# Layer-norm preamble rebalanced across Vector, Scalar and GpSimd: normalisation, fp16 value/remainder split, counter clearing and weight-scale setup

A Trainium2 kernel in raw Bass, reviewed for correctness before it was run.

## The reference

~~~python
import numpy as np
import jax
import jax.numpy as jnp
def _softmax(x, axis=-1):
    return jax.nn.softmax(x, axis=axis)
def _gelu(x):
    return jax.nn.gelu(x, approximate=True)
def _silu(x):
    return jax.nn.silu(x)
def _sigmoid(x):
    return jax.nn.sigmoid(x)
def _layernorm(x, axis=-1, eps=1e-05):
    m = jnp.mean(x, axis=axis, keepdims=True)
    v = jnp.var(x, axis=axis, keepdims=True)
    return (x - m) / jnp.sqrt(v + eps)
def _scatter_add(tgt, idx, src, axis=0):
    return tgt.at[idx].add(src)
def _segment_sum(src, seg, n):
    return jax.ops.segment_sum(src, seg, n)
kernel_name = 'mk_adj_preln_d1_adj_r2_ccc0b9'
def setup_inputs(seed: int=0):
    np.random.seed(seed)
    _w = jnp.asarray
    def _rec_inputs():
        import jax
        import jax.numpy as jnp
        _gk = jax.random.key(seed)
        x = -0.0002928 + 1 * jax.random.normal(jax.random.fold_in(_gk, 1), (8192, 256), jnp.float32)
        _a = jax.random.bernoulli(jax.random.fold_in(_gk, 2), 0.00195312, (8192, 8192))
        _a = jnp.logical_or(_a, jnp.eye(8192, dtype=bool))
        _af = _a.astype(jnp.float32)
        adj = _af
        return (x, adj)
    x, adj = _rec_inputs()
    def _L0_gnn_setup():
        import jax, jax.numpy as jnp
        import numpy as np
        N = 4096
        F_IN = 256
        F_OUT = 256
        DENSITY = 0.01
        key = jax.random.key(seed)
        k_x, k_adj, k_w, k_b = jax.random.split(key, 4)
        input_features = jax.random.normal(k_x, (N, F_IN), dtype=jnp.float32)
        adj = (jax.random.uniform(k_adj, (N, N)) < DENSITY).astype(jnp.float32)
        idx = jnp.arange(N)
        adj = adj.at[idx, idx].set(1.0)
        W = jax.random.normal(k_w, (F_IN, F_OUT), dtype=jnp.float32) / np.sqrt(F_IN)
        b = jax.random.normal(k_b, (F_OUT,), dtype=jnp.float32) * 0.01
        return {'input_features': input_features, 'adj': adj, 'W': W, 'b': b}
    _L0_gnn_all = _L0_gnn_setup()
    _L0_gnn_in = {k: v for k, v in _L0_gnn_all.items() if k in ('W', 'b')}
    del _L0_gnn_all
    return {'x': x, 'adj': adj, 'L0_gnn_W': _L0_gnn_in['W'], 'L0_gnn_b': _L0_gnn_in['b']}
def reference(x, adj, L0_gnn_W, L0_gnn_b):
    import jax
    import jax.numpy as jnp
    def _L0_gnn_ref(input_features, adj, W, b):
        import jax, jax.numpy as jnp
        import numpy as np
        N = 4096
        F_IN = 256
        F_OUT = 256
        DENSITY = 0.01
        A = (adj != 0).astype(input_features.dtype)
        hidden = input_features @ W + b
        deg = jnp.sum(A, axis=0)
        return A @ hidden / deg[:, None]
    h = jnp.maximum(_layernorm(x, axis=-1), 0.0)
    x = x + _L0_gnn_ref(h, adj, L0_gnn_W, L0_gnn_b)
    return x
_drawn_inputs = setup_inputs
def setup_inputs(seed=0):
    import zlib
    import numpy as np
    out = dict(_drawn_inputs(seed))
    spreads = {}
    factors = {'L0_gnn_b': 6.034}
    for name, (base, spread) in spreads.items():
        noise = np.random.default_rng([zlib.crc32(name.encode()), seed]).standard_normal(out[name].shape)
        drawn = base * np.exp(spread * noise) if base else spread * noise
        out[name] = jnp.asarray(drawn.astype(out[name].dtype))
    for name, factor in factors.items():
        out[name] = (out[name] * factor).astype(out[name].dtype)
    return out
~~~

## The kernel before

This version passed the check below.

~~~python
from contextlib import ExitStack
import numpy as np
import concourse.bass as bass
from concourse import mybir
FP32 = mybir.dt.float32
FP16 = mybir.dt.float16
FP8 = mybir.dt.float8e5
I32 = mybir.dt.int32
U32 = mybir.dt.uint32
U16 = mybir.dt.uint16
U8 = mybir.dt.uint8
ALU = mybir.AluOpType
ACT = mybir.ActivationFunctionType
AX = mybir.AxisListType
P = 128
QUADS = 4
QP = P // QUADS
MASK_INT = 4
MASK_FP8 = 2.0 ** -14
LN_EPS = 1e-5
FP16_TOP = 2.0 ** 14
def gnn_kernel(nc, x, adj, w, b, out):
    N, F = x.shape
    TILES = N // P
    QUARTER = N // QUADS
    CHUNKS = 4
    RUN = QUARTER // CHUNKS
    BLOCKS = RUN // P
    LANES = 4
    GROUPS = N // P
    CG = GROUPS // CHUNKS
    PAIRS = GROUPS // 2
    CP = PAIRS // CHUNKS
    FH = F // P
    SLOTS = 2 * CHUNKS
    BODIES = TILES // 2
    SEG = 4
    SEGS = BODIES // SEG
    assert 2 * SEG * QUADS * MASK_INT < 256
    XB = 4
    BATCHES = TILES // XB
    ADJ_X = 2 * CHUNKS
    NB = GROUPS // LANES
    UNITS = [(0, 1), (1, 1), (2, 2), (4, 4), (8, 4), (12, 4)]
    assert UNITS[-1][0] + UNITS[-1][1] == NB
    UP = [(2 * b0, 2 * (b0 + nb)) for b0, nb in UNITS]
    ctx = ExitStack()
    with ctx:
        def sb(name, shape, dt):
            return ctx.enter_context(nc.sbuf_tensor(name, shape, dt))
        def pb(name):
            return ctx.enter_context(nc.psum_tensor(name, [P, 512], FP32))
        def sem(name):
            return ctx.enter_context(nc.semaphore(name))
        h_parts = sb("h_parts", [P, GROUPS, 2 * F], FP16)
        acc = sb("acc", [P, TILES * F], FP32)
        xs = acc[:, :].rearrange("p (g f) -> p g f", f=F)
        adj_in = sb("adj_in", [P, CHUNKS, 4 * RUN], FP32)
        mask = sb("mask", [P, 2, 4 * RUN], U8)
        maskT = sb("maskT", [P, SLOTS, 4 * RUN], FP8)
        counts = sb("counts", [P, CHUNKS, 4 * RUN], U8)
        spare = sb("spare", [P, CHUNKS * 2 * RUN // 4], FP32)
        half = spare[:, :].bitcast(U8).rearrange("p (k n) -> p k n", k=CHUNKS)
        col_sum = sb("col_sum", [P, QUARTER], FP16)
        rel = spare[:, :].rearrange("p (u g f) -> p u g f", u=2, g=2)
        hs = maskT[:, SLOTS - 3:SLOTS, :].bitcast(FP32)
        low = sb("low", [P, 2, F], FP32)
        w_sb = sb("w_sb", [P, FH, F], FP32)
        b_all = sb("b_all", [P, F], FP32)
        b_col = sb("b_col", [P, FH], FP32)
        w_top = sb("w_top", [P, FH], FP32)
        bound = sb("bound", [P, FH], FP32)
        pow2 = sb("pow2", [P, FH], FP32)
        scale = sb("scale", [P, FH], FP32)
        unscale_all = sb("unscale_all", [P, F], FP32)
        ident = sb("ident", [P, P], FP32)
        ones = sb("ones", [P, P], FP32)
        diag = low[:, :, :].rearrange("p i (h m) -> p i h m", h=FH)
        quad = sb("quad", [P, QUADS], FP16)
        stats = sb("stats", [P, CG, 6], FP32)
        mv = sb("mv", [P, GROUPS, 2], FP32)
        veps = sb("veps", [P, GROUPS], FP32)
        rvar = sb("rvar", [P, GROUPS], FP32)
        root = sb("root", [P, GROUPS], FP32)
        newt = sb("newt", [P, 2, CG], FP32)
        rstd = sb("rstd", [P, GROUPS], FP32)
        rdeg = sb("rdeg", [P, TILES], FP32)
        deg_q = sb("deg_q", [P, TILES], FP32)
        ps_x = [pb("ps_x0"), pb("ps_x1")]
        ps_h = [pb("ps_h0"), pb("ps_h1")]
        ps_y = [pb("ps_y0"), pb("ps_y1")]
        ps_m = pb("ps_m")
        s_adj = [sem(f"adj_loaded{c}") for c in range(CHUNKS)]
        s_x = [sem(f"x_loaded{n}") for n in range(len(UNITS))]
        s_w = sem("w_loaded")
        s_bias = sem("bias_loaded")
        s_const = sem("constants_made")
        s_ident = sem("ident_zeroed")
        s_wT = sem("w_transposed")
        s_scale_step = sem("scale_step")
        s_bcast = sem("scales_broadcast")
        s_ws = sem("weights_scaled")
        s_ln = sem("layernorm_step")
        s_rvar = sem("inverse_variance_ready")
        s_root = sem("root_ready")
        s_rstd = sem("rstd_ready")
        s_xn = sem("pair_normalized")
        s_xT = sem("pair_transposed")
        s_relu = sem("pair_relu_done")
        s_hid = sem("pair_hidden_in_psum")
        s_hs = sem("pair_hidden_in_sbuf")
        s_hi = sem("pair_value_written")
        s_lo = sem("pair_remainder_written")
        s_mask = sem("mask_made")
        s_maskT = sem("mask_transposed")
        s_count = sem("counts_added")
        s_flush = sem("flush_step")
        s_zero = sem("counts_zeroed")
        s_used = sem("maskT_used")
        s_low = sem("low_copied")
        s_acc = sem("tile_added")
        s_unscaled = sem("tile_unscaled")
        s_sums = sem("column_sums_ready")
        s_deg = sem("degrees_in_psum")
        s_rdeg = sem("degree_step")
        s_xl = [sem(f"x_again{n}") for n in range(BATCHES)]
        s_fin = sem("batch_final")
        s_out = sem("out_stored")
        block = ctx.enter_context(nc.Block())
        adj_v = adj.rearrange("(t c r) (q k n) -> q k r t c n", c=4, r=QP, q=QUADS, k=CHUNKS)
        x_v = x.rearrange("(q b w l) f -> q w b (l f)", q=QUADS, w=QP, l=LANES)
        xs_v = acc[:, :].rearrange("p (b n) -> p b n", n=LANES * F)
        x_rows = x.rearrange("(t p) f -> p t f", p=P)
        out_rows = out.rearrange("(t p) f -> p t f", p=P)
        def x_again(n):
            if n < ADJ_X:
                at = adj_in[:, n // 2, :][:, (n % 2) * XB * F:(n % 2 + 1) * XB * F]
            elif n < ADJ_X + 2:
                at = counts[:, 2 * (n - ADJ_X):2 * (n - ADJ_X) + 2, :].bitcast(FP32).rearrange("p k n -> p (k n)")
            elif n == ADJ_X + 2:
                at = mask[:, :, :].bitcast(FP32).rearrange("p k n -> p (k n)")
            elif n == ADJ_X + 3:
                at = spare[:, :]
            elif n < ADJ_X + 6:
                at = maskT[:, 2 * (n - ADJ_X - 4):2 * (n - ADJ_X - 4) + 2, :].bitcast(FP32)\
                    .rearrange("p k n -> p (k n)")
            else:
                return x_again(n - ADJ_X - 6)
            return at.rearrange("p (t f) -> p t f", f=F)
        def stationary(slot, blk, lane):
            return maskT[:, slot, :].rearrange("p (b m l) -> p b m l", b=BLOCKS, l=LANES)[:, blk, :, lane]
        @block.sync
        def _(sp):
            def load_adj(tile, chunk):
                for q in range(QUADS):
                    sp.dma_start(adj_in[QP * q:QP * q + QP, chunk, :].rearrange("r (c n) -> r c n", c=4),
                                 adj_v[q, chunk, :, bass.ds(tile, 1), :, :].rearrange("r t c n -> r (t c) n"))\
                      .then_inc(s_adj[chunk], 16)
            for n, (b0, nb) in enumerate(UNITS):
                for q in range(QUADS):
                    sp.dma_start(xs_v[QP * q:QP * q + QP, b0:b0 + nb, :],
                                 x_v[q, :, b0:b0 + nb, :]).then_inc(s_x[n], 16)
                if n >= 3:
                    load_adj(0, n - 3)
            load_adj(0, CHUNKS - 1)
            with sp.Fori(1, TILES) as tile:
                for k in range(CHUNKS):
                    sp.wait_ge(s_mask, tile * CHUNKS + (k + 1 - CHUNKS))
                    load_adj(tile, k)
            def load_x(n):
                sp.dma_start(x_again(n), x_rows[:, XB * n:XB * (n + 1), :]).then_inc(s_xl[n], 16)
            for n in range(ADJ_X):
                if n % 2 == 0:
                    sp.wait_ge(s_mask, (TILES - 1) * CHUNKS + n // 2 + 1)
                load_x(n)
            sp.wait_ge(s_sums, 1)
            for n in range(ADJ_X, ADJ_X + 4):
                load_x(n)
            for n in range(BATCHES):
                if n in (1, 2):
                    sp.wait_ge(s_used, (TILES - 2) * CHUNKS + 2 * n)
                    load_x(ADJ_X + 3 + n)
                sp.wait_ge(s_fin, n + 1)
                sp.dma_start(out_rows[:, XB * n:XB * (n + 1), :],
                             xs[:, XB * n:XB * (n + 1), :]).then_inc(s_out, 16)
                if n + ADJ_X + 6 < BATCHES:
                    load_x(n + ADJ_X + 6)
            sp.wait_ge(s_out, 16 * BATCHES)
        @block.gpsimd
        def _(pool):
            nc.gpsimd.memset(ident[:, :], 0.0).then_inc(s_ident, 1)
            pool.wait_ge(s_ident, 1)
            nc.gpsimd.affine_select(out=ident[:, :], in_=ident[:, :], compare_op=ALU.not_equal, fill=1.0,
                                    base=0, pattern=[[-1, P]], channel_multiplier=1).then_inc(s_const, 1)
            nc.gpsimd.memset(ones[:, :], 1.0).then_inc(s_const, 1)
            def remainder(u):
                pool.wait_ge(s_hi, u + 1)
                nc.gpsimd.tensor_tensor(
                    h_parts[:, 2 * u:2 * u + 2, F:2 * F],
                    hs[:, u % 3, :].rearrange("p (g f) -> p g f", g=2),
                    h_parts[:, 2 * u:2 * u + 2, 0:F], ALU.subtract).then_inc(s_lo, 1)
            for u in range(PAIRS):
                remainder(u)
            with pool.Fori(0, TILES) as tile:
                pool.wait_ge(s_acc, tile + 1)
                nc.gpsimd.tensor_tensor(acc[:, bass.ds(tile * F, F)], acc[:, bass.ds(tile * F, F)],
                                        unscale_all[:, :], ALU.mult).then_inc(s_unscaled, 1)
        @block.scalar
        def _(act):
            act.dma_start(w_sb[:, :, :], w.rearrange("(h p) f -> p h f", p=P)).then_inc(s_w, 16)
            act.dma_start(b_all[:, :], b.rearrange("(o f) -> o f", o=1).broadcast_to([P, F]))\
               .then_inc(s_bias, 16)
            act.dma_start(b_col[:, :], b.rearrange("(h p) -> p h", p=P),
                          allow_slow_non_contiguous=True).then_inc(s_bias, 16)
            def value(u):
                act.wait_ge(s_hs, u + 1)
                nc.scalar.activation(h_parts[:, 2 * u:2 * u + 2, 0:F],
                                     hs[:, u % 3, :].rearrange("p (g f) -> p g f", g=2),
                                     ACT.Copy).then_inc(s_hi, 1)
            def take_root(n):
                b0, nb = UNITS[n]
                at = slice(LANES * b0, LANES * (b0 + nb))
                act.wait_ge(s_rvar, n + 1)
                nc.scalar.activation(root[:, at], rvar[:, at], ACT.Sqrt).then_inc(s_root, 1)
            take_root(0)
            for n, (u0, u1) in enumerate(UP):
                if n + 1 < len(UP):
                    take_root(n + 1)
                for u in range(u0, u1):
                    act.wait_ge(s_xT, u + 1)
                    if u >= 2:
                        act.wait_ge(s_hid, u - 1)
                    nc.scalar.activation(rel[:, u % 2, :, :], ps_x[u % 2][:, :].rearrange("p (g f) -> p g f", g=2),
                                         ACT.Relu).then_inc(s_relu, 1)
                    if u > 0:
                        value(u - 1)
            value(PAIRS - 1)
            def copy_low(tile, bank, first):
                act.wait_ge(s_used, tile * CHUNKS + CHUNKS)
                if not first:
                    act.wait_ge(s_acc, tile - 1)
                nc.scalar.activation(low[:, bank, :], ps_y[bank][:, F:2 * F], ACT.Copy).then_inc(s_low, 1)
            for bank in range(2):
                copy_low(bank, bank, True)
            with act.Fori(1, BODIES) as body:
                for bank in range(2):
                    copy_low(body * 2 + bank, bank, False)
        @block.vector
        def _(dve):
            nc.vector.memset(quad[:, :], 0.0).then_inc(s_scale_step, 1)
            dve.wait_ge(s_scale_step, 1)
            for q in range(QUADS):
                nc.vector.memset(quad[QP * q:QP * (q + 1), q:q + 1], 1.0)
            scale_steps = [1]
            def scale_step(ins):
                scale_steps[0] += 1
                ins.then_inc(s_scale_step, 1)
                dve.wait_ge(s_scale_step, scale_steps[0])
            dve.wait_ge(s_bias, 32)
            nc.vector.scalar_tensor_tensor(out=bound[:, :], in0=b_col[:, :], scalar=-1.0, in1=b_col[:, :],
                                           op0=ALU.mult, op1=ALU.max)
            dve.wait_ge(s_wT, 1)
            scale_step(nc.vector.tensor_reduce(w_top[:, :], ps_x[0][:, :].rearrange("p (h k) -> p h k", h=FH),
                                               AX.X, ALU.max, apply_absolute_value=True))
            scale_step(nc.vector.scalar_tensor_tensor(out=bound[:, :], in0=w_top[:, :], scalar=float(F),
                                                      in1=bound[:, :], op0=ALU.mult, op1=ALU.add))
            scale_step(nc.vector.tensor_scalar(bound[:, :], bound[:, :], 2.0 ** -100, None, ALU.max))
            scale_step(nc.vector.tensor_scalar(pow2[:, :].bitcast(I32), bound[:, :].bitcast(I32), 0x7F800000, None,
                                               ALU.bitwise_and))
            scale_step(nc.vector.reciprocal(scale[:, :], pow2[:, :]))
            scale_step(nc.vector.tensor_scalar(scale[:, :], scale[:, :], FP16_TOP, None, ALU.mult))
            dve.wait_ge(s_const, 1)
            for h in range(FH):
                nc.vector.tensor_scalar(diag[:, 0, h, :], ident[:, :], scale[:, h:h + 1], None, ALU.mult)
                last = nc.vector.tensor_scalar(diag[:, 1, h, :], ident[:, :], pow2[:, h:h + 1], None, ALU.mult)
            scale_step(last)
            def scale_weights():
                dve.wait_ge(s_bcast, 1)
                for h in range(FH):
                    nc.vector.tensor_tensor(w_sb[:, h, :], w_sb[:, h, :], ps_m[:, 0:F], ALU.mult)
                nc.vector.tensor_tensor(b_all[:, :], b_all[:, :], ps_m[:, 0:F], ALU.mult)
                assert FP16_TOP * MASK_FP8 == 1.0
                nc.vector.tensor_copy(unscale_all[:, :], ps_m[:, F:2 * F]).then_inc(s_ws, 1)
            ln_steps = [0]
            def ln_step(ins):
                ln_steps[0] += 1
                ins.then_inc(s_ln, 1)
                dve.wait_ge(s_ln, ln_steps[0])
            def statistics(g):
                return nc.vector.bn_stats(stats[:, g % CG, :], xs[:, g, :])
            def inverse_deviation(n):
                b0, nb = UNITS[n]
                at = slice(LANES * b0, LANES * (b0 + nb))
                for g in range(LANES * b0, LANES * (b0 + nb)):
                    last = nc.vector.bn_aggr(mv[:, g, :], stats[:, g % CG, :])
                ln_step(last)
                ln_step(nc.vector.tensor_scalar(veps[:, at], mv[:, at, 1], LN_EPS, None, ALU.add))
                nc.vector.reciprocal(rvar[:, at], veps[:, at]).then_inc(s_rvar, 1)
                dve.wait_ge(s_root, n + 1)
                ln_step(nc.vector.tensor_tensor(newt[:, 0, 0:at.stop - at.start], root[:, at], root[:, at], ALU.mult))
                ln_step(nc.vector.tensor_tensor(newt[:, 1, 0:at.stop - at.start], newt[:, 0, 0:at.stop - at.start],
                                                veps[:, at], ALU.mult))
                ln_step(nc.vector.tensor_scalar(newt[:, 0, 0:at.stop - at.start], newt[:, 1, 0:at.stop - at.start],
                                                -0.5, 1.5, ALU.mult, ALU.add))
                nc.vector.tensor_tensor(rstd[:, at], root[:, at], newt[:, 0, 0:at.stop - at.start],
                                        ALU.mult).then_inc(s_rstd, 1)
            def normalize(u):
                for g in (2 * u, 2 * u + 1):
                    last = nc.vector.tensor_scalar(xs[:, g, :], xs[:, g, :], mv[:, g, 0:1], rstd[:, g:g + 1],
                                                   ALU.subtract, ALU.mult)
                last.then_inc(s_xn, 1)
            def add_bias(u):
                dve.wait_ge(s_hid, u + 1)
                if u >= 3:
                    dve.wait_ge(s_lo, u - 2)
                nc.vector.tensor_tensor(hs[:, u % 3, :].rearrange("p (g f) -> p g f", g=2),
                                        ps_h[u % 2][:, :].rearrange("p (g f) -> p g f", g=2),
                                        b_all[:, None, :].broadcast_to([P, 2, F]), ALU.add).then_inc(s_hs, 1)
            def make_mask(tile, parity, k, refill):
                n = tile * CHUNKS + k
                m = k % 2
                dve.wait_ge(s_adj[k], tile * (16 * QUADS) + 16 * QUADS)
                nc.vector.tensor_scalar(mask[:, m, :], adj_in[:, k, :], 0.0, float(MASK_INT),
                                        ALU.not_equal, ALU.mult).then_inc(s_mask, 1)
                dve.wait_ge(s_mask, n + 1)
                if refill:
                    dve.wait_ge(s_used, n + 1 - SLOTS)
                nc.vector.transpose(
                    maskT[:, parity * CHUNKS + k, :].bitcast(U32).rearrange("p (b c r) -> p b c r", b=BLOCKS, c=4),
                    mask[:, m, :].bitcast(U32).rearrange("p (c b w) -> p b c w", c=4, b=BLOCKS))\
                  .then_inc(s_maskT, 1)
                nc.vector.tensor_tensor(counts[:, k, :].bitcast(U16), counts[:, k, :].bitcast(U16),
                                        mask[:, m, :].bitcast(U16), ALU.add).then_inc(s_count, 1)
            def add_low(tile, bank):
                dve.wait_ge(s_low, tile + 1)
                nc.vector.tensor_tensor(acc[:, bass.ds(tile * F, F)], ps_y[bank][:, 0:F], low[:, bank, :],
                                        ALU.add).then_inc(s_acc, 1)
            def flush(seg, last):
                c16 = counts[:, :, :].bitcast(U16)
                h16 = half[:, :, :].bitcast(U16)
                dve.wait_ge(s_count, (seg + 1) * (2 * SEG * CHUNKS))
                nc.vector.tensor_tensor(h16, c16[:, :, 0:RUN], c16[:, :, RUN:2 * RUN], ALU.add).then_inc(s_flush, 1)
                dve.wait_ge(s_flush, seg * 3 + 1)
                nc.vector.tensor_tensor(h16[:, :, 0:RUN // 2], h16[:, :, 0:RUN // 2], h16[:, :, RUN // 2:RUN],
                                        ALU.add).then_inc(s_flush, 1)
                if not last:
                    nc.vector.memset(counts[:, :, :].bitcast(U32), 0).then_inc(s_zero, 1)
                dve.wait_ge(s_flush, seg * 3 + 2)
                nc.vector.tensor_tensor(col_sum[:, :].rearrange("p (k n) -> p k n", k=CHUNKS),
                                        col_sum[:, :].rearrange("p (k n) -> p k n", k=CHUNKS),
                                        half[:, :, 0:RUN], ALU.add).then_inc(s_flush, 1)
            def body_steps(body):
                for parity in range(2):
                    for k in range(CHUNKS):
                        make_mask(body * 2 + parity, parity, k, True)
                    add_low(body * 2 + (parity - 2), parity)
            for n in range(2):
                dve.wait_ge(s_x[n], 16 * QUADS)
                for g in range(2 * UP[n][0], 2 * UP[n][1]):
                    last = statistics(g)
                ln_step(last)
                inverse_deviation(n)
                if n == 0:
                    dve.wait_ge(s_rstd, 1)
                    for u in range(*UP[0]):
                        normalize(u)
            scale_weights()
            nc.vector.memset(col_sum[:, :], 0.0)
            nc.vector.memset(counts[:, :, :].bitcast(U32), 0).then_inc(s_zero, 1)
            for n in range(len(UNITS)):
                u0, u1 = UP[n]
                if n + 2 < len(UNITS):
                    dve.wait_ge(s_x[n + 2], 16 * QUADS)
                    ahead = list(range(2 * UP[n + 2][0], 2 * UP[n + 2][1]))
                else:
                    ahead = []
                per = -(-len(ahead) // (u1 - u0))
                coming = list(range(*UP[n + 1])) if n + 1 < len(UNITS) else []
                if coming:
                    dve.wait_ge(s_rstd, n + 2)
                for u in range(u0, u1):
                    for v in coming[(len(coming) * (u - u0)) // (u1 - u0):(len(coming) * (u - u0 + 1)) // (u1 - u0)]:
                        normalize(v)
                    for g in ahead[per * (u - u0):per * (u - u0 + 1)]:
                        last = statistics(g)
                    add_bias(u)
                    if u % CP == CP // 2 and u > CP:
                        make_mask(0, 0, u // CP - 1, False)
                if ahead:
                    ln_step(last)
                    inverse_deviation(n + 2)
            make_mask(0, 0, CHUNKS - 1, False)
            dve.wait_ge(s_lo, PAIRS)
            for k in range(CHUNKS):
                make_mask(1, 1, k, False)
            with dve.Fori(1, SEG) as body:
                body_steps(body)
            flush(0, False)
            with dve.Fori(1, SEGS - 1) as seg:
                with dve.Fori(0, SEG) as r:
                    body_steps(seg * SEG + r)
                flush(seg, False)
            with dve.Fori((SEGS - 1) * SEG, BODIES) as body:
                body_steps(body)
            flush(SEGS - 1, True)
            nc.vector.drain().then_inc(s_sums, 1)
            dve.wait_ge(s_deg, 1)
            nc.vector.tensor_scalar(deg_q[:, :].rearrange("p (q b) -> p b q", q=QUADS),
                                    ps_m[:, 0:TILES].rearrange("p (b q) -> p b q", q=QUADS),
                                    1.0 / MASK_INT, None, ALU.mult).then_inc(s_rdeg, 1)
            dve.wait_ge(s_rdeg, 1)
            nc.vector.reciprocal(rdeg[:, :], deg_q[:, :]).then_inc(s_rdeg, 1)
            dve.wait_ge(s_rdeg, 2)
            for n in range(BATCHES):
                if n == BATCHES - 1:
                    add_low(TILES - 2, 0)
                    add_low(TILES - 1, 1)
                dve.wait_ge(s_xl[n], 16)
                dve.wait_ge(s_unscaled, XB * (n + 1))
                for t in range(XB):
                    tile = XB * n + t
                    last = nc.vector.scalar_tensor_tensor(
                        out=xs[:, tile, :], in0=xs[:, tile, :], scalar=rdeg[:, tile:tile + 1],
                        in1=x_again(n)[:, t, :], op0=ALU.mult, op1=ALU.add)
                last.then_inc(s_fin, 1)
        @block.tensor
        def _(pe):
            pe.wait_ge(s_const, 1)
            pe.wait_ge(s_w, 16)
            for fh in range(FH):
                for kh in range(FH):
                    last = nc.tensor.transpose(ps_x[0][:, (fh * FH + kh) * P:(fh * FH + kh + 1) * P],
                                               w_sb[:, kh, fh * P:(fh + 1) * P], ident[:, :])
            last.then_inc(s_wT, 1)
            pe.wait_ge(s_const, 2)
            pe.wait_ge(s_scale_step, 8)
            for i in range(2):
                for h in range(FH):
                    last = nc.tensor.matmul(ps_m[:, (i * FH + h) * P:(i * FH + h + 1) * P], ones[:, :],
                                            diag[:, i, h, :], start=True, stop=True)
            last.then_inc(s_bcast, 1)
            def transpose_pair(u):
                pe.wait_ge(s_xn, u + 1)
                if u >= 2:
                    pe.wait_ge(s_relu, u - 1)
                for g in range(2):
                    for h in range(FH):
                        last = nc.tensor.transpose(ps_x[u % 2][:, (g * FH + h) * P:(g * FH + h + 1) * P],
                                                   xs[:, 2 * u + g, h * P:(h + 1) * P], ident[:, :])
                last.then_inc(s_xT, 1)
            def multiply_pair(u):
                pe.wait_ge(s_relu, u + 1)
                if u == 0:
                    pe.wait_ge(s_ws, 1)
                if u >= 2:
                    pe.wait_ge(s_hs, u - 1)
                for g in range(2):
                    for h in range(FH):
                        last = nc.tensor.matmul(ps_h[u % 2][:, g * F:(g + 1) * F],
                                                rel[:, u % 2, g, h * P:(h + 1) * P], w_sb[:, h, :],
                                                start=(h == 0), stop=(h == FH - 1))
                last.then_inc(s_hid, 1)
            def hidden(k):
                for u in range(k * CP, (k + 1) * CP):
                    transpose_pair(u)
                    if u > k * CP:
                        multiply_pair(u - 1)
                multiply_pair((k + 1) * CP - 1)
            def multiply_chunk(tile, parity, k, reuse):
                pe.wait_ge(s_maskT, tile * CHUNKS + (k + 1))
                if k == 0 and reuse:
                    pe.wait_ge(s_acc, tile - 1)
                nc.tensor.nop(nofuse=True)
                for blk in range(BLOCKS):
                    for lane in range(LANES):
                        g = (k * BLOCKS + blk) * LANES + lane
                        last = nc.tensor.matmul(ps_y[parity][:, :], stationary(parity * CHUNKS + k, blk, lane),
                                                h_parts[:, g, :], start=(g == 0), stop=(g == GROUPS - 1))
                last.then_inc(s_used, 1)
            hidden(0)
            for k in range(1, CHUNKS):
                hidden(k)
                pe.wait_ge(s_lo, k * CP)
                multiply_chunk(0, 0, k - 1, False)
            pe.wait_ge(s_lo, PAIRS)
            multiply_chunk(0, 0, CHUNKS - 1, False)
            for k in range(CHUNKS):
                multiply_chunk(1, 1, k, False)
            with pe.Fori(1, BODIES - 1) as body:
                for parity in range(2):
                    for k in range(CHUNKS):
                        multiply_chunk(body * 2 + parity, parity, k, True)
            for k in range(CHUNKS):
                if k == CHUNKS - 2:
                    pe.wait_ge(s_sums, 1)
                    for blk in range(QUARTER // P):
                        last = nc.tensor.matmul(ps_m[:, QUADS * blk:QUADS * (blk + 1)],
                                                col_sum[:, blk * P:(blk + 1) * P], quad[:, :],
                                                start=True, stop=True)
                    last.then_inc(s_deg, 1)
                multiply_chunk(TILES - 2, 0, k, True)
            for k in range(CHUNKS):
                multiply_chunk(TILES - 1, 1, k, True)
_INS = ["x", "adj", "L0_gnn_W", "L0_gnn_b"]
def kernel(**inputs):
    import concourse.bacc as bacc
    from concourse.bass_utils import run_bass_kernel_spmd
    nc = bacc.Bacc("TRN2", target_bir_lowering=False, num_devices=1)
    arrays, args = {}, []
    for name in _INS:
        a = np.ascontiguousarray(inputs[name])
        arrays[f"in_{name}_dram"] = a
        args.append(nc.dram_tensor(f"in_{name}_dram", a.shape, mybir.dt.from_np(a.dtype), kind="ExternalInput").ap())
    out = nc.dram_tensor("out_0_dram", inputs["x"].shape, FP32, kind="ExternalOutput").ap()
    gnn_kernel(nc, *args, out)
    r = run_bass_kernel_spmd(nc, [arrays], core_ids=[0])
    return r.results[0]["out_0_dram"]
~~~

## The change

The change takes work off the Vector engine before the main matmul loop. Normalisation becomes a ScalarE `Identity` activation with per-partition `scale=rstd` and `bias=shift`, where `shift` is minus the mean times `rstd`. GpSimd now writes both the fp16 value and its remainder, and clears `counts` and `col_sum`. The weight-bound computation moves behind the first unit's statistics, so the first unit's layer norm no longer waits for the weights.

~~~diff
--- before.py
+++ after.py
@@ -83,8 +83,9 @@
         rvar = sb("rvar", [P, GROUPS], FP32)
         root = sb("root", [P, GROUPS], FP32)
         newt = sb("newt", [P, 2, CG], FP32)
         rstd = sb("rstd", [P, GROUPS], FP32)
+        shift = sb("shift", [P, GROUPS], FP32)
         rdeg = sb("rdeg", [P, TILES], FP32)
         deg_q = sb("deg_q", [P, TILES], FP32)
         ps_x = [pb("ps_x0"), pb("ps_x1")]
         ps_h = [pb("ps_h0"), pb("ps_h1")]
@@ -192,16 +193,19 @@
             pool.wait_ge(s_ident, 1)
             nc.gpsimd.affine_select(out=ident[:, :], in_=ident[:, :], compare_op=ALU.not_equal, fill=1.0,
                                     base=0, pattern=[[-1, P]], channel_multiplier=1).then_inc(s_const, 1)
             nc.gpsimd.memset(ones[:, :], 1.0).then_inc(s_const, 1)
-            def remainder(u):
+            nc.gpsimd.memset(counts[:, :, :].bitcast(U32), 0)
+            nc.gpsimd.memset(col_sum[:, :], 0.0).then_inc(s_zero, 1)
+            def split(u):
+                pair = hs[:, u % 3, :].rearrange("p (g f) -> p g f", g=2)
+                pool.wait_ge(s_hs, u + 1)
+                nc.gpsimd.tensor_copy(h_parts[:, 2 * u:2 * u + 2, 0:F], pair).then_inc(s_hi, 1)
                 pool.wait_ge(s_hi, u + 1)
-                nc.gpsimd.tensor_tensor(
-                    h_parts[:, 2 * u:2 * u + 2, F:2 * F],
-                    hs[:, u % 3, :].rearrange("p (g f) -> p g f", g=2),
-                    h_parts[:, 2 * u:2 * u + 2, 0:F], ALU.subtract).then_inc(s_lo, 1)
+                nc.gpsimd.tensor_tensor(h_parts[:, 2 * u:2 * u + 2, F:2 * F], pair,
+                                        h_parts[:, 2 * u:2 * u + 2, 0:F], ALU.subtract).then_inc(s_lo, 1)
             for u in range(PAIRS):
-                remainder(u)
+                split(u)
             with pool.Fori(0, TILES) as tile:
                 pool.wait_ge(s_acc, tile + 1)
                 nc.gpsimd.tensor_tensor(acc[:, bass.ds(tile * F, F)], acc[:, bass.ds(tile * F, F)],
                                         unscale_all[:, :], ALU.mult).then_inc(s_unscaled, 1)
@@ -211,31 +215,37 @@
             act.dma_start(b_all[:, :], b.rearrange("(o f) -> o f", o=1).broadcast_to([P, F]))\
                .then_inc(s_bias, 16)
             act.dma_start(b_col[:, :], b.rearrange("(h p) -> p h", p=P),
                           allow_slow_non_contiguous=True).then_inc(s_bias, 16)
-            def value(u):
-                act.wait_ge(s_hs, u + 1)
-                nc.scalar.activation(h_parts[:, 2 * u:2 * u + 2, 0:F],
-                                     hs[:, u % 3, :].rearrange("p (g f) -> p g f", g=2),
-                                     ACT.Copy).then_inc(s_hi, 1)
             def take_root(n):
                 b0, nb = UNITS[n]
                 at = slice(LANES * b0, LANES * (b0 + nb))
                 act.wait_ge(s_rvar, n + 1)
                 nc.scalar.activation(root[:, at], rvar[:, at], ACT.Sqrt).then_inc(s_root, 1)
+            def normalize(u):
+                for g in (2 * u, 2 * u + 1):
+                    last = nc.scalar.activation(xs[:, g, :], xs[:, g, :], ACT.Identity,
+                                                bias=shift[:, g:g + 1], scale=rstd[:, g:g + 1])
+                last.then_inc(s_xn, 1)
             take_root(0)
+            act.wait_ge(s_rstd, 1)
+            for u in range(*UP[0]):
+                normalize(u)
+            take_root(1)
             for n, (u0, u1) in enumerate(UP):
-                if n + 1 < len(UP):
-                    take_root(n + 1)
+                coming = list(range(*UP[n + 1])) if n + 1 < len(UP) else []
+                if coming:
+                    act.wait_ge(s_rstd, n + 2)
                 for u in range(u0, u1):
                     act.wait_ge(s_xT, u + 1)
                     if u >= 2:
                         act.wait_ge(s_hid, u - 1)
                     nc.scalar.activation(rel[:, u % 2, :, :], ps_x[u % 2][:, :].rearrange("p (g f) -> p g f", g=2),
                                          ACT.Relu).then_inc(s_relu, 1)
-                    if u > 0:
-                        value(u - 1)
-            value(PAIRS - 1)
+                    for v in coming[(len(coming) * (u - u0)) // (u1 - u0):(len(coming) * (u - u0 + 1)) // (u1 - u0)]:
+                        normalize(v)
+                if n + 2 < len(UP):
+                    take_root(n + 2)
             def copy_low(tile, bank, first):
                 act.wait_ge(s_used, tile * CHUNKS + CHUNKS)
                 if not first:
                     act.wait_ge(s_acc, tile - 1)
@@ -255,26 +265,27 @@
             def scale_step(ins):
                 scale_steps[0] += 1
                 ins.then_inc(s_scale_step, 1)
                 dve.wait_ge(s_scale_step, scale_steps[0])
-            dve.wait_ge(s_bias, 32)
-            nc.vector.scalar_tensor_tensor(out=bound[:, :], in0=b_col[:, :], scalar=-1.0, in1=b_col[:, :],
-                                           op0=ALU.mult, op1=ALU.max)
-            dve.wait_ge(s_wT, 1)
-            scale_step(nc.vector.tensor_reduce(w_top[:, :], ps_x[0][:, :].rearrange("p (h k) -> p h k", h=FH),
-                                               AX.X, ALU.max, apply_absolute_value=True))
-            scale_step(nc.vector.scalar_tensor_tensor(out=bound[:, :], in0=w_top[:, :], scalar=float(F),
-                                                      in1=bound[:, :], op0=ALU.mult, op1=ALU.add))
-            scale_step(nc.vector.tensor_scalar(bound[:, :], bound[:, :], 2.0 ** -100, None, ALU.max))
-            scale_step(nc.vector.tensor_scalar(pow2[:, :].bitcast(I32), bound[:, :].bitcast(I32), 0x7F800000, None,
-                                               ALU.bitwise_and))
-            scale_step(nc.vector.reciprocal(scale[:, :], pow2[:, :]))
-            scale_step(nc.vector.tensor_scalar(scale[:, :], scale[:, :], FP16_TOP, None, ALU.mult))
-            dve.wait_ge(s_const, 1)
-            for h in range(FH):
-                nc.vector.tensor_scalar(diag[:, 0, h, :], ident[:, :], scale[:, h:h + 1], None, ALU.mult)
-                last = nc.vector.tensor_scalar(diag[:, 1, h, :], ident[:, :], pow2[:, h:h + 1], None, ALU.mult)
-            scale_step(last)
+            def bound_columns():
+                dve.wait_ge(s_bias, 32)
+                nc.vector.scalar_tensor_tensor(out=bound[:, :], in0=b_col[:, :], scalar=-1.0, in1=b_col[:, :],
+                                               op0=ALU.mult, op1=ALU.max)
+                dve.wait_ge(s_wT, 1)
+                scale_step(nc.vector.tensor_reduce(w_top[:, :], ps_x[0][:, :].rearrange("p (h k) -> p h k", h=FH),
+                                                   AX.X, ALU.max, apply_absolute_value=True))
+                scale_step(nc.vector.scalar_tensor_tensor(out=bound[:, :], in0=w_top[:, :], scalar=float(F),
+                                                          in1=bound[:, :], op0=ALU.mult, op1=ALU.add))
+                scale_step(nc.vector.tensor_scalar(bound[:, :], bound[:, :], 2.0 ** -100, None, ALU.max))
+                scale_step(nc.vector.tensor_scalar(pow2[:, :].bitcast(I32), bound[:, :].bitcast(I32), 0x7F800000, None,
+                                                   ALU.bitwise_and))
+                scale_step(nc.vector.reciprocal(scale[:, :], pow2[:, :]))
+                scale_step(nc.vector.tensor_scalar(scale[:, :], scale[:, :], FP16_TOP, None, ALU.mult))
+                dve.wait_ge(s_const, 1)
+                for h in range(FH):
+                    nc.vector.tensor_scalar(diag[:, 0, h, :], ident[:, :], scale[:, h:h + 1], None, ALU.mult)
+                    last = nc.vector.tensor_scalar(diag[:, 1, h, :], ident[:, :], pow2[:, h:h + 1], None, ALU.mult)
+                scale_step(last)
             def scale_weights():
                 dve.wait_ge(s_bcast, 1)
                 for h in range(FH):
                     nc.vector.tensor_tensor(w_sb[:, h, :], w_sb[:, h, :], ps_m[:, 0:F], ALU.mult)
@@ -301,15 +312,12 @@
                 ln_step(nc.vector.tensor_tensor(newt[:, 1, 0:at.stop - at.start], newt[:, 0, 0:at.stop - at.start],
                                                 veps[:, at], ALU.mult))
                 ln_step(nc.vector.tensor_scalar(newt[:, 0, 0:at.stop - at.start], newt[:, 1, 0:at.stop - at.start],
                                                 -0.5, 1.5, ALU.mult, ALU.add))
-                nc.vector.tensor_tensor(rstd[:, at], root[:, at], newt[:, 0, 0:at.stop - at.start],
-                                        ALU.mult).then_inc(s_rstd, 1)
-            def normalize(u):
-                for g in (2 * u, 2 * u + 1):
-                    last = nc.vector.tensor_scalar(xs[:, g, :], xs[:, g, :], mv[:, g, 0:1], rstd[:, g:g + 1],
-                                                   ALU.subtract, ALU.mult)
-                last.then_inc(s_xn, 1)
+                ln_step(nc.vector.tensor_tensor(rstd[:, at], root[:, at], newt[:, 0, 0:at.stop - at.start],
+                                                ALU.mult))
+                nc.vector.scalar_tensor_tensor(out=shift[:, at], in0=mv[:, at, 0], scalar=-1.0, in1=rstd[:, at],
+                                               op0=ALU.mult, op1=ALU.mult).then_inc(s_rstd, 1)
             def add_bias(u):
                 dve.wait_ge(s_hid, u + 1)
                 if u >= 3:
                     dve.wait_ge(s_lo, u - 2)
@@ -354,34 +362,26 @@
                     for k in range(CHUNKS):
                         make_mask(body * 2 + parity, parity, k, True)
                     add_low(body * 2 + (parity - 2), parity)
             for n in range(2):
+                if n == 1:
+                    bound_columns()
                 dve.wait_ge(s_x[n], 16 * QUADS)
                 for g in range(2 * UP[n][0], 2 * UP[n][1]):
                     last = statistics(g)
                 ln_step(last)
                 inverse_deviation(n)
-                if n == 0:
-                    dve.wait_ge(s_rstd, 1)
-                    for u in range(*UP[0]):
-                        normalize(u)
             scale_weights()
-            nc.vector.memset(col_sum[:, :], 0.0)
-            nc.vector.memset(counts[:, :, :].bitcast(U32), 0).then_inc(s_zero, 1)
+            dve.wait_ge(s_zero, 1)
             for n in range(len(UNITS)):
                 u0, u1 = UP[n]
                 if n + 2 < len(UNITS):
                     dve.wait_ge(s_x[n + 2], 16 * QUADS)
                     ahead = list(range(2 * UP[n + 2][0], 2 * UP[n + 2][1]))
                 else:
                     ahead = []
                 per = -(-len(ahead) // (u1 - u0))
-                coming = list(range(*UP[n + 1])) if n + 1 < len(UNITS) else []
-                if coming:
-                    dve.wait_ge(s_rstd, n + 2)
                 for u in range(u0, u1):
-                    for v in coming[(len(coming) * (u - u0)) // (u1 - u0):(len(coming) * (u - u0 + 1)) // (u1 - u0)]:
-                        normalize(v)
                     for g in ahead[per * (u - u0):per * (u - u0 + 1)]:
                         last = statistics(g)
                     add_bias(u)
                     if u % CP == CP // 2 and u > CP:
~~~

## The check

The check is the build for the chip, then a run in the instruction-level simulator with its race detector on. The run must end, and the outputs must be finite and agree with the reference within bounds. The ways it can end:

A. it passes
B. a data race: two accesses to the same memory (SBUF, PSUM or DRAM) that nothing orders, a PSUM bank conflict among them
C. a semaphore race: a wait that different increments can meet, or an increment or clear that is not ordered with a wait and can change what the wait sees
D. deadlock or hang: instructions wait on each other for ever, whether the build finds the cycle, the simulator stops, or the run times out
E. NaN or inf turns up in an output or on the way
F. wrong values: finite, but they differ from the reference by more than the check allows
G. a read of memory that was never written or still holds another tile's data, or an access out of bounds
H. the build refuses the kernel: no space, an operand or instruction that the hardware rules do not allow, or a check of the builder such as low-precision accumulation
I. the chip stops the program with an error

## The review, before the run

Sizes: GROUPS = 64, PAIRS = 32, CP = 8, and UP = (0,2), (2,4), (4,8), (8,16), (16,24), (24,32).

**Deadlock in the reordered ScalarE stream (highest risk).**
- At unit n, ScalarE waits for `s_rstd` n+2. That needs `inverse_deviation(n+1)`, which VectorE runs at the end of its unit n-1, or in the prologue for n = 0. It in turn needs `take_root(n+1)`, which ScalarE issues at the end of its own unit n-1.
- `take_root(n+1)` waits for `s_rvar`, which follows `add_bias` of the last pair of unit n-1. Within one chunk, PE issues `transpose_pair(u+1)` before `multiply_pair(u)`, so that `add_bias` needs the first pair of unit n normalised. ScalarE has done so in the `coming` slices, before `take_root`.
- Unit 0: ScalarE runs relu 0, norm 2, relu 1, norm 3, root 2. PE runs T0, T1, M0, T2, M1. VectorE reaches rvar 3 after M1. This closes.
- Units 1 to 3 close in the same way. Pairs 8 and 16 start new chunks, so M7 and M15 do not need T8 or T16.
- Roots issued are 0, 1, then 2 to 5, which makes six.
- Prologue: `bound_columns` needs only `s_wT`, the bias and `ident`. PE needs `s_scale_step` 8, and the steps are still 1 + 6 + 1 = 8. `take_root(1)` comes before ScalarE's wait for `s_rstd` 2, and VectorE supplies rvar 2 without needing `hidden(0)`.

**`xs` (now written by ScalarE).** VectorE waits for all 64 counts of `s_x[n]`, reads with `bn_stats`, then passes `ln_step(last)`. `s_rstd` rises later, on the `shift` instruction, so both the load and the statistics reads precede the in-place activation. `last.then_inc(s_xn, 1)` covers both groups of a pair in ScalarE order, and PE waits `s_xn` u+1. The later `acc` overwrite in `add_low` waits `s_low`, which comes after every normalise on ScalarE and, through `s_used`, after every transpose.

**`rstd`, `shift`.** `rstd` now goes through `ln_step` before `shift` reads it. The `shift` instruction carries `s_rstd`, so one wait covers both operands. Every column is written.

**`hs`, `h_parts`.** GpSimd waits `s_hs` u+1, copies, and waits its own `s_hi` u+1 before the subtract reads the value back. `s_lo` therefore implies that both halves are written. VectorE reuses a `hs` slot after `s_lo` u-2, which covers both reads of pair u-3. The slots alias `maskT` 5 to 7, and slots 4 to 7 are first overwritten after `dve.wait_ge(s_lo, PAIRS)`.

**`counts`, `col_sum`.** Only the second GpSimd memset increments `s_zero`. In-order completion covers the first: each Q7 core takes instructions in order, and completion needs all eight cores. VectorE waits `s_zero` 1 before any mask work. VectorE's own increments of `s_zero` in `flush` come after that wait in its program, so only GpSimd's increment can meet it.

**PSUM.** The weight transposes in `ps_x[0]` are reduced before `s_scale_step` reaches 8, and PE waits for that before pair 0 reuses the bank. `ps_m` is read after `s_bcast`. The `ps_x` and `ps_h` handshakes keep their counts.

**Aliases.** `rel`/`half` and `diag`/`low` keep their old ordering.

**Space.** `shift` adds 256 bytes per partition. The total is about 210,900 bytes, against the roughly 208 KiB (212,992) that the Trainium skill's SBUF page leaves usable. It is tight but fits.

**Legality.** The ScalarE page allows `[128,1]` pointer operands for scale and bias. GpSimd touches only SBUF. The fp32-to-fp16 copy uses a plain 3-D pattern.

**Numerics.** x·rstd − mean·rstd differs from the old form only by fp32 rounding. The remainder is taken from the stored value, so a different cast rounding would be compensated.

The place that deserves least trust is the pair of GpSimd memsets sharing one increment, together with `s_zero` having increments from two engines. The ordering above closes both.

Chances: A 91%, B 3%, C 1%, D 2%, E 0.5%, F 0.5%, G 0.5%, H 1%, I 0.5%.

Forecast: A

## The result

The version passed the check.

## Which parts matter

Each of these was run through the same check:

- the change without its part at lines 196 to 219 (from `def remainder(u):`) of the kernel before: deadlocked ("DeadlockException: Deadlock detected! / simulate(): machine quiescent with 18 timeline(s) still parked — deadlock: /   core 0 I-1505: parked on SemWait { wait: SyncWait { sync_type: semaphore, id: 124, ant_name: Some("pair_relu_done"), wait_mode: sem_ge_imm, wait_value: Some(3), wait_reg: None }, receive_overhead_ns: 12 }")

## Why

**What the left-out run shows.** With lines 196 to 219 of the kernel before put back, GpSimd has the old `remainder(u)` and no memset that increments `s_zero`. This takes the two memsets as part of the piece removed, as the diff groups them. `value(u)` is defined again on ScalarE, but its calls lie outside those lines and stay deleted.

Two waits then have no reachable increment:
- VectorE runs `dve.wait_ge(s_zero, 1)` right after `scale_weights()`. The only other increments of `s_zero` are its own, in `flush`, later in the same stream.
- GpSimd's `remainder(0)` waits for `s_hi` 1, which nothing raises.

The printed wait, `pair_relu_done` at 3, follows from the first.
- VectorE, parked ahead of unit 0, never reaches `inverse_deviation(2)`, so `s_rvar` stays at 2.
- ScalarE runs relu 0, normalise 2, relu 1, normalise 3, then `take_root(2)`, which waits for `s_rvar` 3. Relu 2 lies after it.
- PE's order is T0, T1, M0, T2, M1, T3, M2. M2 is `multiply_pair(2)`, the first PE wait for `s_relu` 3.

PE therefore waits for ScalarE, ScalarE for VectorE, and VectorE for a missing memset. Had only `s_hi` been missing, `add_bias` would run for pairs 0 to 2, root 2 would pass and relu 2 would run. The value 3 thus points to `s_zero` as the stop behind this wait. The other parked timelines are not printed.

**ScalarE order in the full change.** `take_root(n + 2)` comes at the end of unit n, after the `coming` normalisations. Its `s_rvar` needs `add_bias` of unit n's last pair. Within a chunk, PE issues T of the next pair before M of that one, so the next unit's first pair must already be normalised. At the boundaries at pairs 2 and 4, both inside chunk 0, the `coming` slices see to it. Placing `take_root(n + 2)` before those slices would close a cycle there; not run.

**`xs` written in place by ScalarE.** The statistics read `xs` on VectorE, and `ln_step(last)` waits for them. `s_rstd` rises only on the later `shift` instruction. ScalarE waits with `act.wait_ge(s_rstd, 1)`, and later for n + 2, before it normalises the unit.

**`rstd` into `shift`.** `rstd` now goes through `ln_step` before `shift` reads it. Without that wait nothing would order a read-after-write on one engine, and the Trainium skill's "VectorE: DVE Perf Modes" page says such reads can be stale. Keeping `s_rstd` on the `rstd` instruction would have let ScalarE read `shift` too early. Neither slip was run.

**`hs` and `h_parts`.** GpSimd copies after `s_hs`, waits for its own `s_hi`, subtracts, then raises `s_lo`. So `s_lo` covers both halves of `h_parts` and both reads of `hs`. VectorE's `dve.wait_ge(s_lo, u - 2)` releases the slot of pair u - 3, which is the same slot of three.

**`counts` and `col_sum`.** One increment, on the second memset, stands for both. The race detector accepted this.

**Weight bound.** The steps still number 1 + 6 + 1 = 8, matching `pe.wait_ge(s_scale_step, 8)`. `bound_columns()` now follows unit 0's statistics, which need nothing from PE.

**Numerics.** `shift` is -mean·rstd, so scale and bias give (x - mean)·rstd up to rounding. The remainder is taken from the stored value, so it absorbs the copy's rounding.

**Not settled.** The left-out run tests only that producers and waits moved together. No run tests the other orderings one by one, and none shows speed.

## On a chip

The pass leaves open whether ScalarE's table `Sqrt` and the GpSimd fp32-to-fp16 copy give close enough values on a chip, and whether GpSimd's larger share costs time through the SBUF ports it shares with VectorE. The table error and the shared ports rest on the skill's ScalarE and SBUF pages; the copy's rounding on a chip rests on nothing shown, though the code's remainder would absorb a different rounding.

## The review in hindsight

The forecast was right. The deciding step was the trace of the reordered ScalarE stream: "Unit 0: ScalarE runs relu 0, norm 2, relu 1, norm 3, root 2. PE runs T0, T1, M0, T2, M1. VectorE reaches rvar 3 after M1." That chain of three engines is the one along which the left-out run stops: with VectorE held at `s_zero`, root 2 never gets rvar 3, relu 2 is never issued, and PE stays on `s_relu` 3.

The review also named the two GpSimd memsets and `s_zero` as the least trusted place and closed it from program order. It noted that VectorE's own increments in `flush` come after the wait, so "only GpSimd's increment can meet it". The left-out run agrees: without the memsets nothing frees VectorE. No real flaw stands out.

## What to carry to other kernels

When work moves from one engine to another, list for each semaphore who still increments it and who waits on it; a wait kept without its moved producer can park its engine, and the tool may name another that is two steps away. Where an engine gains a blocking wait in the middle of its stream, write out the order of all engines around each loop boundary and check that what the wait needs does not lie behind it. If a producer splits into two dependent instructions, put the completion signal on the last and order the pair with a wait of its own, since the skill's VectorE page says that program order alone does not make a read-after-write safe there.
